# A change to a kernel

A Trainium2 kernel in Tile. Each change is traced through the code before it is run; then its result is given, and at the end why.

## The reference

~~~python
import numpy as np
import jax
import jax.numpy as jnp
def _softmax(x, axis=-1):
    return jax.nn.softmax(x, axis=axis)
def _gelu(x):
    return jax.nn.gelu(x, approximate=True)
def _silu(x):
    return jax.nn.silu(x)
def _sigmoid(x):
    return jax.nn.sigmoid(x)
def _layernorm(x, axis=-1, eps=1e-05):
    m = jnp.mean(x, axis=axis, keepdims=True)
    v = jnp.var(x, axis=axis, keepdims=True)
    return (x - m) / jnp.sqrt(v + eps)
def _scatter_add(tgt, idx, src, axis=0):
    return tgt.at[idx].add(src)
def _segment_sum(src, seg, n):
    return jax.ops.segment_sum(src, seg, n)
kernel_name = 'mk_gnn_preln_d1_gnn_r8_98e71b'
def setup_inputs(seed: int=0):
    np.random.seed(seed)
    _w = jnp.asarray
    def _rec_inputs():
        import jax
        import jax.numpy as jnp
        _gk = jax.random.key(seed)
        x = -0.0005121 + 1.001 * jax.random.normal(jax.random.fold_in(_gk, 1), (12500, 64), jnp.float32)
        _s = jax.random.randint(jax.random.fold_in(_gk, 2), (100000,), 0, 12500, jnp.int32)
        _d = jax.random.randint(jax.random.fold_in(_gk, 3), (100000,), 0, 12500, jnp.int32)
        _loop = jnp.arange(12500, dtype=jnp.int32)
        src = jnp.concatenate([_s, _d, _loop])
        dst = jnp.concatenate([_d, _s, _loop])
        _o = jnp.argsort(dst, stable=True)
        src = src[_o]
        dst = dst[_o]
        edge_weight1 = jax.random.uniform(jax.random.fold_in(_gk, 12), (212500, 1), jnp.float32, 0.0, 0.999999)
        return (x, src, dst, edge_weight1)
    x, src, dst, edge_weight1 = _rec_inputs()
    def _L0_gnn_setup():
        import jax, jax.numpy as jnp
        import numpy as np
        N_NODES = 6250
        N_EDGES = 100000
        NODE_NF = 64
        HIDDEN_NF = 128
        def _linear_params(key, fan_in, fan_out):
            kw, kb = jax.random.split(key)
            bound = 1.0 / np.sqrt(fan_in)
            W = jax.random.uniform(kw, (fan_in, fan_out), minval=-bound, maxval=bound, dtype=jnp.float32)
            b = jax.random.uniform(kb, (fan_out,), minval=-bound, maxval=bound, dtype=jnp.float32)
            return (W, b)
        key = jax.random.key(seed)
        ks = jax.random.split(key, 8)
        h = jax.random.normal(ks[0], (N_NODES, NODE_NF), dtype=jnp.float32)
        row = jax.random.randint(ks[1], (N_EDGES,), 0, N_NODES)
        col = jax.random.randint(ks[2], (N_EDGES,), 0, N_NODES)
        dist = jax.random.uniform(ks[3], (N_EDGES, 1), dtype=jnp.float32)
        eW1, eb1 = _linear_params(ks[4], 2 * NODE_NF + 1, HIDDEN_NF)
        eW2, eb2 = _linear_params(ks[5], HIDDEN_NF, HIDDEN_NF)
        nW1, nb1 = _linear_params(ks[6], HIDDEN_NF + NODE_NF, HIDDEN_NF)
        nW2, nb2 = _linear_params(ks[7], HIDDEN_NF, NODE_NF)
        return {'h': h, 'row': row, 'col': col, 'dist': dist, 'eW1': eW1, 'eb1': eb1, 'eW2': eW2, 'eb2': eb2, 'nW1': nW1, 'nb1': nb1, 'nW2': nW2, 'nb2': nb2}
    _L0_gnn_all = _L0_gnn_setup()
    _L0_gnn_in = {k: v for k, v in _L0_gnn_all.items() if k in ('eW1', 'eb1', 'eW2', 'eb2', 'nW1', 'nb1', 'nW2', 'nb2')}
    del _L0_gnn_all
    return {'x': x, 'src': src, 'dst': dst, 'edge_weight1': edge_weight1, 'L0_gnn_eW1': _L0_gnn_in['eW1'], 'L0_gnn_eb1': _L0_gnn_in['eb1'], 'L0_gnn_eW2': _L0_gnn_in['eW2'], 'L0_gnn_eb2': _L0_gnn_in['eb2'], 'L0_gnn_nW1': _L0_gnn_in['nW1'], 'L0_gnn_nb1': _L0_gnn_in['nb1'], 'L0_gnn_nW2': _L0_gnn_in['nW2'], 'L0_gnn_nb2': _L0_gnn_in['nb2']}
def reference(x, src, dst, edge_weight1, L0_gnn_eW1, L0_gnn_eb1, L0_gnn_eW2, L0_gnn_eb2, L0_gnn_nW1, L0_gnn_nb1, L0_gnn_nW2, L0_gnn_nb2):
    import jax
    import jax.numpy as jnp
    def _L0_gnn_ref(h, row, col, dist, eW1, eb1, eW2, eb2, nW1, nb1, nW2, nb2):
        import jax, jax.numpy as jnp
        import numpy as np
        N_NODES = 6250
        N_EDGES = 100000
        NODE_NF = 64
        HIDDEN_NF = 128
        def _linear_params(key, fan_in, fan_out):
            kw, kb = jax.random.split(key)
            bound = 1.0 / np.sqrt(fan_in)
            W = jax.random.uniform(kw, (fan_in, fan_out), minval=-bound, maxval=bound, dtype=jnp.float32)
            b = jax.random.uniform(kb, (fan_out,), minval=-bound, maxval=bound, dtype=jnp.float32)
            return (W, b)
        edge_in = jnp.concatenate([h[row], h[col], dist], axis=1)
        e = jax.nn.silu(edge_in @ eW1 + eb1)
        e = jax.nn.silu(e @ eW2 + eb2)
        agg = jax.ops.segment_sum(e, row, num_segments=h.shape[0])
        node_in = jnp.concatenate([h, agg], axis=1)
        out = jax.nn.silu(node_in @ nW1 + nb1) @ nW2 + nb2
        return out
    h = jnp.maximum(_layernorm(x, axis=-1), 0.0)
    x = x + _L0_gnn_ref(h, src, dst, edge_weight1, L0_gnn_eW1, L0_gnn_eb1, L0_gnn_eW2, L0_gnn_eb2, L0_gnn_nW1, L0_gnn_nb1, L0_gnn_nW2, L0_gnn_nb2)
    return x
_drawn_inputs = setup_inputs
def setup_inputs(seed=0):
    import zlib
    import numpy as np
    out = dict(_drawn_inputs(seed))
    spreads = {}
    factors = {'edge_weight1': 43.543, 'L0_gnn_eb1': 2.706, 'L0_gnn_nb1': 4.602}
    for name, (base, spread) in spreads.items():
        noise = np.random.default_rng([zlib.crc32(name.encode()), seed]).standard_normal(out[name].shape)
        drawn = base * np.exp(spread * noise) if base else spread * noise
        out[name] = jnp.asarray(drawn.astype(out[name].dtype))
    for name, factor in factors.items():
        out[name] = (out[name] * factor).astype(out[name].dtype)
    return out
~~~

## The kernel

This version passes the check below. Parts that the changes do not touch are left out, as marked.

~~~python
import itertools
from contextlib import ExitStack
import concourse.bass as bass
import concourse.tile as tile
from concourse import mybir
from concourse._compat import with_exitstack
from concourse.masks import make_identity
F32 = mybir.dt.float32
F32R = mybir.dt.float32r
F16 = mybir.dt.float16
BF16 = mybir.dt.bfloat16
I32 = mybir.dt.int32
AF = mybir.ActivationFunctionType
OP = mybir.AluOpType
# ... lines 15 to 17 left out
P = 128
L = 125
WL = 60
STEP = 25
SPAN = 3 * STEP + WL
FEW = 12
HB = 64
BLK = 1024
HALF = BLK // 2
TB = BLK // P
PAIR = 2 * BLK
G = 4
W = 144
# ... lines 31 to 33 left out
ENDS = [P * sum(n for n, _, _ in LEVELS[: w + 1]) for w in range(len(LEVELS))]
SURE = [end - spare for end, (_, _, spare) in zip(ENDS, LEVELS)]
ROWS = ENDS[-1]
CAP = ROWS // P
FIRST = 4
ZP, ZB = 96, 5
# ... lines 40 to 43 left out
def rows_of(ap, parts):
    return bass.AP(tensor=ap.tensor, offset=ap.offset, ap=[[0, parts], [1, ap.shape[-1]]])
def halves(ap):
    return ap.bitcast(F32R)
@with_exitstack
def tile_gnn(ctx: ExitStack, tc: tile.TileContext, x, src, dst, ew, eW1, eb1, eW2, eb2, nW1, nb1, nW2, nb2, out):
    nc = tc.nc
    N, D = x.shape
    H = eW2.shape[0]
    E = src.shape[0]
    assert D == 64 and H == P and N % L == 0
    NB = N // L
    assert NB % G == 0 and NB <= P
    NP = -(-E // PAIR)
# ... lines 58 to 63 stand in the diff
    zeros = const.tile([ZP, P * G * W // ZP], F32, name="zeros")
    nc.gpsimd.memset(zeros, 0.0)
    quads = q[: NB * ROWS, :].rearrange("(b s) w -> b (s w)", s=G * ROWS)
    fills = [
        (w, B, r)
        for w, (_, _, spare) in enumerate(LEVELS)
# ... lines 70 to 74 left out
    def fill(w, B, r):
        part = quads[B : B + ZB, r * G * W : min(r + P, ENDS[w]) * G * W].rearrange("b (r n) -> r b n", r=ZP)
        i = nc.scalar.dma_start(part, zeros[:, None, : part.shape[-1]].to_broadcast(list(part.shape))).ins
        for group in ("rows", "loads"):
            tc.declare_no_dep(i, group=group, reason="rows of ranks that lie before the empty slots")
        tc.add_to_no_dep_group(f"fills{w}", i)
        filled[w].append(i.name)
    def rows16(dma, to, of):
# ... lines 83 to 89 stand in the diff
    fp1 = feeding.enter_context(tc.tile_pool(name="fp1", bufs=1, side="right"))
    lp = listing.enter_context(tc.tile_pool(name="lists", bufs=1, side="right"))
    xss = [fp1.tile([P, CH, D], F32, name=f"xs{i}") for i in range(3)]
    x0 = lp.tile([P, NE, D], F32, name="x0")
# ... lines 94 to 154 stand in the diff
    w1n = const.tile([P, H], F32, name="w1n")
# ... lines 156 to 161 stand in the diff
    nc.vector.tensor_scalar(plus, part, HB - 0.5, None, op0=OP.is_gt)
    nc.vector.scalar_tensor_tensor(same, plus, -float(HB), part, op0=OP.mult, op1=OP.add)
    row = const.tile([P, 2], F32, name="row")
    nc.vector.tensor_copy(row[:, 0:1], same)
    nc.vector.tensor_scalar(row[:, 1:2], plus, float(STEP), None, op0=OP.mult)
    nc.vector.tensor_scalar(plus, same, float(WL + 2), None, op0=OP.is_equal)
# ... lines 168 to 174 stand in the diff
    nc.vector.tensor_scalar(since, diff, 0.5, float(G), op0=OP.is_lt, op1=OP.mult)
    earlier = const.tile([P, TB, TB], BF16, name="earlier")
# ... lines 177 to 186 stand in the diff
    rowsD = const.tile([P, NT, 2, HALF], BF16, name="rowsD")
    tb0 = dram.tile([P * NE, 2 * H], F32, name="tb0")
    tb00 = dram.tile([P * G, 2 * H], F32, name="tb00")
    ta_buckets, tb_buckets = (t.rearrange("(l b) f -> l b f", b=NB) for t in (ta, tb))
    def product(s, hr, ps, tag, to):
        abs_ = []
        for a in range(2):
# ... lines 194 to 216 stand in the diff
            for g in range(2):
                nc.gpsimd.dma_start(win[at : at + 3, g, a], three2)
    for xs in xss:
        nc.gpsimd.memset(xs, 0.0)
    w2 = const.tile([P, H], F32, name="w2")
    w1g = const.tile([P, H], F32, name="w1g")
    w2n = const.tile([P, D], F32, name="w2n")
    nb1c = const.tile([P, 1], F32, name="nb1c")
    nb2b = const.tile([P, D], F32, name="nb2b")
# ... lines 226 to 232 left out
        nc.gpsimd.dma_start(nb1c, bass.AP(tensor=nb1.tensor, offset=nb1.offset, ap=[[1, P], [1, 1]]))
# ... lines 234 to 245 left out
    def nodes(B, xr, zo, ps, sb, tag, bank=None, then=()):
# ... lines 247 to 263 left out
        os_ = sb.tile([L, G, D], F32, name="os")
        nc.vector.tensor_tensor(os_, o, xr, op=OP.add)
        for more in then:
            nc.vector.tensor_copy(bank, more())
        yield
        rows16(nc.sync.dma_start, out_rows[:, b : b + G, :], os_)
    NQ, NA, NO = 4, 3, 5
    ld = ctx.enter_context(tc.tile_pool(name="ld", bufs=3))
    wk = ctx.enter_context(tc.tile_pool(name="wk", bufs=2))
# ... lines 273 to 287 stand in the diff
        nc.tensor.matmul(misc, before, none[:, 0:1].to_broadcast([P, G * P]), start=True, stop=True)
        nc.vector.tensor_scalar(numbers, nodes1[:, :NB], -1.0, None, op0=OP.add)
        nc.vector.tensor_copy(spots, nodes1)
        zone = const.tile([P, NB], F32, name="zone")
        nc.vector.tensor_scalar(zone, nodes1[:, :NB], -(0.5 + G / 2), 1.0 / G, op0=OP.add, op1=OP.mult)
# ... lines 293 to 312 stand in the diff
        def spread(s):
            if s < nblocks:
                p, g = s // 2, s % 2
# ... lines 316 to 322 stand in the diff
                table, end = (tb0, NE * P) if s < EARLY else (tb, NB * P)
                if s < 2 * FIRST_PAIRS:
                    table, end = tb00, G * P
                assert s < EARLY or len(done_b) == NB // G
                if g == 0:
                    of = identb[:, p % HB :: HB][:, :, None].to_broadcast([P, 2, HB])
                    nc.scalar.copy(sels[p % NW].rearrange("p (a m) -> p a m", a=2), of)
                    at = nc.sync.value_load(base_i[:, p : p + 1], min_val=0, max_val=end - SPAN)
                    for a in range(2):
                        rows = table[bass.ds(at, SPAN), :]
                        of = [[2 * H, WL], [4 * STEP * H, 2], [1, 2 * H]]
# ... lines 334 to 340 stand in the diff
            for _ in before_count.pop(s, ()):
                pass
            win, pick = blk[s]
            p, g = s // 2, s % 2
            def picked():
                bc = lists.pop(s)
                nc.vector.scalar_tensor_tensor(halves(pick), bc, same, extras[p % 2][:, g], op0=OP.is_equal, op1=OP.add)
            n = min(BLK, E - s * BLK)
            mine = bkt[:, g * TB : (g + 1) * TB, p]
# ... lines 350 to 354 left out
            for k, m, at in shape:
                if k * m:
                    nc.vector.tensor_tensor(
                        oh[:k, at : at + m],
                        numbers[:k, None, :].to_broadcast([k, m, NB]),
                        mine[:k, at : at + m, None].to_broadcast([k, m, NB]),
                        op=OP.is_equal,
                    )
            each = wk.tile([P, NB], BF16, name="each")
            with nc.allow_low_precision("whole numbers up to eight"):
                nc.vector.tensor_reduce(each, oh.rearrange("p t b -> p b t"), AX.X, OP.add)
            spread(s)
            yield
            if s:
# ... lines 369 to 376 stand in the diff
            nc.vector.tensor_tensor(
                alike, mine[:, :, None].to_broadcast(wide), mine[:, None, :].to_broadcast(wide), op=OP.is_equal
            )
            nc.vector.tensor_tensor(terms[:, :, NB:], alike, earlier, op=OP.mult)
            yield
            nc.vector.tensor_tensor(terms[:, :, :NB], oh, upto[:, None, :].to_broadcast([P, TB, NB]), op=OP.mult)
            rank = wk.tile([P, TB], F32, name="rank")
            nc.vector.tensor_reduce(rank, terms, AX.X, OP.add)
# ... lines 385 to 392 stand in the diff
            limits = [(SURE[w] + 0.1, OP.is_gt) for w in ready_at if s + 1 == ready_at[w]]
            closed = s + 1 == nblocks or needed[s + 1] != needed[s]
            if closed:
                limits.append((SURE[needed[s]] - 0.1, OP.is_lt))
            if s + 1 == nblocks:
                limits.append((ROWS + 0.1, OP.is_gt))
            for limit, op in limits:
                u = wk.tile([1, NB + 1], F32, name="u")
                nc.vector.tensor_tensor(u[:, :NB], upto[:1], zone[:1], op=OP.subtract)
# ... lines 402 to 414 left out
        def send(s):
            p, g = s // 2, s % 2
            win, pick = blk.pop(s)
# ... lines 418 to 420 left out
            to = ranked.pop(s)
            places = locE[:, g * TB : (g + 1) * TB, p].rearrange("p (a i t) -> p i t a", a=2, i=2)
            for i in range(2):
# ... lines 424 to 440 left out
                for ts, k in same:
                    at = places[:, i, ts, :k]
                    nc.scalar.copy(qs[:, ts, :k, H:], at[:, :, :, None].to_broadcast(list(at.shape) + [W - H]))
                for a in range(2):
                    for t in range(2 * i, 2 * i + 2):
# ... lines 446 to 460 left out
                            for zeroed in filled[w] if s >= ready_at[w] else []:
                                tc.add_manual_dep(ins, zeroed, AFTER)
                        tc.add_to_no_dep_group("rows", ins)
                        tc.add_to_no_dep_group(f"rows{needed[s]}", ins)
                        last_rows[s] = ins
                yield
        last_rows = {}
        def send_all(s0, s1):
            for s in range(s0, s1):
                load(s + 2)
# ... lines 471 to 477 stand in the diff
                    pending[needed[s]] -= j == PIECES - 1
                    yield
                if s + 1 == nblocks:
                    pending[needed[s]] -= 1
                    yield
        batches = [(w, B, n) for w, (n, _, _) in enumerate(LEVELS) for B in range(NB // G)]
        steps = [(w, B, n, g) for w, B, n in batches for g in range(n)]
        PIECES = 1 + TB // G
        pending = [needed.count(w) for w in range(len(LEVELS))]
# ... lines 487 to 489 left out
        def fetch(i):
# ... lines 491 to 494 left out
            at = B * G * ROWS + G * (ENDS[c] - n * P)
# ... lines 496 to 516 left out
        def of(k):
# ... lines 518 to 529 left out
        def s_pt(k):
# ... lines 531 to 537 left out
            for b, same in itertools.groupby(range(G), lambda t: tiles[t][1]):
                same = list(same)
                cols = slice(same[0], same[-1] + 1)
                for i in range(2):
                    nc.tensor.matmul(
# ... lines 543 to 547 left out
                        skip_group_check=True,
# ... lines 549 to 593 left out
        def s_add(k):
# ... lines 595 to 603 left out
            if c == len(LEVELS) - 1:
# ... lines 605 to 607 left out
                tails.append(nodes(B, *node_in[B], mm, ndp[1], "mm", bank, then))
        tails, node_in = [], {}
        turn = [
            (s_pt, 1), (s_add, -2), None, (s_bias, 1), (s_p2, 0), (s_one, 3), None, (s_turn, 2), (s_one_t, 2), None, (s_seg, -1), None,
        ]
        hooks = sum(1 for s in turn if s is None)
        def norm(xs, n):
            xs = xs[:, :n, :]
            wide = [P, n, D]
# ... lines 617 to 623 stand in the diff
            var = fp.tile([P, NE], F32, name="var")[:, :n]
            nc.vector.tensor_reduce(var, xs, AX.X, OP.add)
            nc.vector.tensor_scalar(var, var, 1.0 / D, EPS, op0=OP.mult, op1=OP.add)
            nc.scalar.activation(var, var, AF.Sqrt)
            yield
            nc.vector.reciprocal(var, var)
            nc.vector.scalar_tensor_tensor(xs, cen, 0.0, var[:, :, None].to_broadcast(wide), op0=OP.max, op1=OP.mult)
            yield
        def turned(xs, g):
            ht = mm.tile([P, G // 2, P], F32, name="ht", tag="mm")
            for i in range(G // 2):
                nc.tensor.transpose(
                    ht[:, i, :], xs[:, g + 2 * i : g + 2 * i + 2, :].rearrange("p j d -> p (j d)"), ident
                )
            hr = fp.tile([P, G // 2, P], F32, name="hr")
            nc.scalar.copy(hr, ht)
            return hr
        def first_rows(g):
# ... lines 642 to 648 stand in the diff
            for to in ([tb00.rearrange("(p j) f -> p j f", j=G)] if g == 0 else []) + [rows]:
                nc.sync.dma_start(to, got.rearrange("p g k h -> p g (k h)"))
            yield
        def loaded(b0, n, xs):
            for part_ in (slice(0, 112), slice(112, L)):
                nc.sync.dma_start(xs[part_, :n, :], x_rows[part_, b0 : b0 + n, :])
            yield
        def normed(b0, n, xs):
            yield from norm(xs, n)
            yield
            ready.add(b0)
        def products(b0, g, xs):
            assert b0 in ready
            b = b0 + g
# ... lines 663 to 669 stand in the diff
                half = slice(a * D, (a + 1) * D)
                nc.tensor.matmul(zo[a], w1n[half, :], hr[half, :, :L], start=True, stop=True)
            for a in range(2):
                nc.scalar.copy(zos.rearrange("p (i a l) -> p i a l", a=2, l=L)[:, :, a], zo[a])
            yield
            nc.sync.dma_start(own[:, b // G, :], zos)
# ... lines 676 to 682 stand in the diff
            yield
        def turns(todo, width):
            todo, doing = [x if type(x) is tuple else (None, x) for x in todo], []
            while todo or doing:
                if todo and len(doing) < width and (todo[0][0] is None or todo[0][0] in ready):
                    doing.append(todo.pop(0)[1])
                for d in list(doing):
                    if next(d, 0) == 0:
# ... lines 691 to 699 stand in the diff
            )
            nc.vector.tensor_scalar(
# ... lines 702 to 727 stand in the diff
            yield
            nc.vector.tensor_scalar(t[:, of], sf[:, of], 0.5 - NB / 2, 1.0 / NB, op0=OP.add, op1=OP.mult)
            nc.vector.tensor_scalar(t[:, of], t[:, of], float(3 * 2**22), None, op0=OP.add)
            nc.vector.tensor_scalar(t[:, of], t[:, of], -float(3 * 2**22), None, op0=OP.add)
# ... lines 732 to 749 stand in the diff
            fv, low = f.rearrange("p t g e -> p (t g) e"), lo.rearrange("p t g -> p (t g)")
            for i, (op, sign, limit) in enumerate(((OP.max, 1.0, WL - 0.5), (OP.min, -1.0, 0.5))):
                for j in range(2 * NT):
                    nc.vector.tensor_reduce(ends[:, i, j : j + 1], fv[:, j : j + 1, :], AX.X, op)
                    yield
                nc.vector.tensor_tensor(ends[:, i, :], ends[:, i, :], low, op=OP.subtract)
                nc.vector.tensor_scalar(ends[:, i, :], ends[:, i, :], sign, limit, op0=OP.mult, op1=OP.is_gt)
                yield
            nc.vector.tensor_reduce(bad[:, 0:1], ends.rearrange("p i g -> p (i g)"), AX.X, OP.max)
            yield
        def groups():
            starts = list(range(0, NB, CH))
            size = lambda b0: min(CH, NB - b0)
            of = [(b0, size(b0), xss[i % len(xss)]) for i, b0 in enumerate(starts)]
            todo = [loaded(*of[0]), loaded(*of[1]), normed(*of[0])]
            for i, b0 in enumerate(starts):
                if i + 2 < len(starts):
                    todo.append((b0, loaded(*of[i + 2])))
                todo += [(b0, products(b0, g, of[i][2])) for g in range(0, size(b0), G)]
                if i + 1 < len(starts):
                    todo.insert(len(todo) - size(b0) // G + 1, normed(*of[i + 1]))
            return todo
# ... lines 772 to 812 stand in the diff
        lda = work.enter_context(tc.tile_pool(name="lda", bufs=NA))
        ones_ = work.enter_context(tc.tile_pool(name="ones", bufs=NO))
        ndp = []
        pieces = send_all(2 * FIRST, nblocks)
        LEAD = 3 * PIECES
        total = PIECES * (nblocks - 2 * FIRST)
        goal_of = lambda w: min(PIECES * (LEVELS[w][1] - 2 * FIRST) + LEAD, total)
# ... lines 820 to 828 left out
        first = -3
# ... lines 830 to 838 left out
        at = 0
        ending = [(s_add, -2), (s_seg, -1), None, None, (s_add, -1), None, None]
        for k in range(first, len(steps) + 1):
            for s in turn if k < len(steps) else ending:
                if s is None:
                    w, _, n, g = steps[min(max(k, 0), len(steps) - 1)]
# ... lines 845 to 873 left out
    with tc.If(flag > 0):
        general_sums(tc, N, E, NB, H, src, dst, ew, ta, tb, aggT, eW1[2 * D : 2 * D + 1, :], eb1, w2, ident, ones, eb2r, part)
        with tc.tile_pool(name="fin", bufs=2) as fin, tc.tile_pool(name="fps", bufs=4, space=PSUM) as fps:
# ... lines 877 to 879 left out
def general_sums(tc, N, E, NB, H, src, dst, ew, ta, tb, aggT, w1d_row, eb1, w2, ident, ones, eb2r, part):
# ... lines 881 to 883 left out
    with ExitStack() as ctx:
        gd = ctx.enter_context(tc.tile_pool(name="gd", bufs=1, space=DRAM))
        gc = ctx.enter_context(tc.tile_pool(name="gc", bufs=1))
        gw = ctx.enter_context(tc.tile_pool(name="gw", bufs=1))
# ... lines 888 to 900 left out
        before = gc.tile([P, P], F32, name="before")
        nc.vector.tensor_scalar(before, diff, 0.0, None, op0=OP.is_lt)
        spare = gc.tile([P, 1], F32, name="spare")
        nc.vector.tensor_scalar(spare, part, float(N), None, op0=OP.add)
        def tile_of(at, n):
# ... lines 906 to 915 left out
            for k, (idx, table) in enumerate(((si, ta[:]), (di, tb[:]))):
                got = gw.tile([P, 2 * H], F32, name=f"got{k}")
# ... lines 918 to 925 left out
            sf = gw.tile([P, 1], F32, name="gsf")
# ... lines 927 to 935 left out
            to = gw.tile([P, 1], F32, name="gto")
# ... lines 937 to 951 left out
            add = gw.tile([P, H], F32, name="gadd")
# ... lines 953 to 994 left out
~~~

## The check

Each version is built for the chip and then run in the instruction-level simulator with its race detector on. The run must end, and the outputs must be finite and agree with the reference within bounds. A version can fail by a data race, a semaphore race, a deadlock, NaN or inf, wrong values, a read of memory that it has not written, or a refusal by the build. The simulator fills memory that was never written with NaN and refuses most reads of bytes that still belong to an earlier tile. Tile gives a tile its slot at its first write; tiles of one tag take their slots in the order in which the code first writes them, while other ready work may be reordered; a deadlock over slots is found when the kernel is built.

## Change 1, to the kernel above

~~~diff
--- before.py
+++ after.py
@@ -58,6 +58,12 @@
     LAST = E - (NP - 1) * PAIR
     PAD = PAIR - LAST
     assert LEVELS[-1][1] == -(-E // BLK) and PAD < BLK and PAD % FEW == 0 and (-PAD) % HALF >= FEW
+    work = ExitStack()
+    work.enter_context(
+        tc.manual_schedule(
+            engines={mybir.EngineType.PE, mybir.EngineType.DVE, mybir.EngineType.Activation, mybir.EngineType.SP}
+        )
+    )
     const = ctx.enter_context(tc.tile_pool(name="const", bufs=1))
     dram = ctx.enter_context(tc.tile_pool(name="dram", bufs=1, space=DRAM))
     q = dram.tile([(NB * CAP + 1) * P, W], F32, name="q")
@@ -83,7 +89,7 @@
         for part in (slice(0, 112), slice(112, L)):
             dma(to[part], of[part])
     CH = 12
-    NE, EARLY, FIRST_PAIRS = 16, 30, 2
+    NE, EARLY, FIRST_PAIRS = 16, 30, 3
     x_rows = x.rearrange("(l b) d -> l b d", b=NB)
     feeding, listing = ExitStack(), ExitStack()
     fp = feeding.enter_context(tc.tile_pool(name="fp", bufs=3, side="right"))
@@ -94,61 +100,16 @@
     srcR = lp.tile([NP, PAIR], I32, name="srcR")
     NT = -(-NP // HB)
     dstR = lp.tile([P, NT, 2, HALF], I32, name="dstR")
-    firstR = lp.tile([P, NT], I32, name="firstR")
     sf, t = (lp.tile([NP, PAIR], F32, name=n) for n in ("sf", "t"))
     f = lp.tile([P, NT, 2, HALF], F32, name="f")
     lo = lp.tile([P, NT, 2], F32, name="lo")
     ewR, ewH = (lp.tile([NP, PAIR], F32, name=n) for n in ("ewR", "ewH"))
-    nc.vector.memset(srcR[96:NP, LAST:], N)
-    nc.vector.memset(ewR[96:NP, LAST:], 0.0)
-    nc.vector.memset(firstR, 0)
-    for a in range(2):
-        nc.vector.memset(dstR[a * HB + HB // 2 : (a + 1) * HB, NT - 1], (2 + a) * STEP)
-    ones = const.tile([1, P], F32, name="ones")
-    nc.vector.memset(ones, 1.0)
-    warm = const.tile([1, 1], F32, name="warm")
-    nc.scalar.activation(warm, ones[:, 0:1], AF.Sqrt)
-    for j0, j1 in ((0, G), (G, NE)):
-        nc.sync.dma_start(x0[:, j0:j1], x[j0 * P : j1 * P, :].rearrange("(p j) d -> p j d", j=j1 - j0))
-    vec = lambda v, lo_, n, m: bass.AP(tensor=v.tensor, offset=v.offset + lo_, ap=[[m, n], [1, m]])
-    three = lp.tile([3, H], F32, name="three")
-    three2 = lp.tile([3, 2, H], F32, name="three2")
-    nc.scalar.dma_start(three[0:2, :], rows_of(eW1[2 * D : 2 * D + 1, :], 2))
-    nc.scalar.dma_start(three[2:3, :], rows_of(eb1, 1))
-    for to, v, queue in ((srcR, src, nc.sync), (ewR, ew, nc.scalar)):
-        for p0, p1 in ((0, 96), (96, NP - 1)):
-            queue.dma_start(to[p0:p1, :], vec(v, p0 * PAIR, p1 - p0, PAIR))
-        queue.dma_start(to[NP - 1 : NP, :LAST], vec(v, (NP - 1) * PAIR, 1, LAST))
-    shown = lambda p0, n, lo_, dims: bass.AP(tensor=dst.tensor, offset=dst.offset + p0 * PAIR + lo_, ap=[[PAIR, n]] + dims)
-    MORE = LAST - BLK - HALF
-    for T in range(NT):
-        for a in range(2):
-            whole = min(HB, NP - T * HB) - (a == 1 and T == NT - 1)
-            for n0, n1 in ((0, HB // 2), (HB // 2, HB)):
-                n1 = min(n1, whole)
-                of = shown(T * HB + n0, n1 - n0, a * HALF, [[BLK, 2], [1, HALF]])
-                nc.sync.dma_start(dstR[a * HB + n0 : a * HB + n1, T], of)
-            n = min(HB, NP - T * HB)
-            nc.scalar.dma_start(firstR[a * HB : a * HB + n, T : T + 1], shown(T * HB, n, 0, [[1, 1]]))
-    at = HB + NP - 1 - (NT - 1) * HB
-    nc.sync.dma_start(dstR[at : at + 1, NT - 1, 0], shown(NP - 1, 1, HALF, [[1, HALF]]))
-    nc.sync.dma_start(dstR[at : at + 1, NT - 1, 1, :MORE], shown(NP - 1, 1, BLK + HALF, [[1, MORE]]))
-    last = bass.AP(tensor=dst.tensor, offset=dst.offset + E - FEW, ap=[[PAD, 1], [0, PAD // FEW], [1, FEW]])
-    nc.scalar.dma_start(dstR[at : at + 1, NT - 1, 1, MORE:].rearrange("p (r e) -> p r e", e=FEW), last)
     ident = const.tile([P, P], F32, name="ident")
     make_identity(nc, ident)
-    identb = const.tile([P, P], BF16, name="identb")
-    nc.vector.tensor_copy(identb, ident)
     part_i = const.tile([P, 1], I32, name="part_i")
     nc.gpsimd.iota(part_i, pattern=[[0, 1]], base=0, channel_multiplier=1)
-    part = const.tile([P, 1], F32, name="part")
-    nc.vector.tensor_copy(part, part_i)
-    part1 = const.tile([P, 1], F32, name="part1")
-    nc.vector.tensor_scalar(part1, part, 1.0, None, op0=OP.add)
     nodes_i = const.tile([P, L], I32, name="nodes_i")
     nc.gpsimd.iota(nodes_i, pattern=[[1, L]], base=1, channel_multiplier=0)
-    nodes1 = const.tile([P, L], F32, name="nodes1")
-    nc.vector.tensor_copy(nodes1, nodes_i)
     diff = const.tile([P, P], I32, name="diff")
     nc.gpsimd.iota(diff, pattern=[[1, P]], base=0, channel_multiplier=-1)
     w1 = const.tile([P, 2, H], F32, name="w1")
@@ -156,6 +117,60 @@
     for a in range(2):
         half = slice(a * D, (a + 1) * D)
         nc.gpsimd.dma_start(w1[half, :, :], eW1[: 2 * D, :].rearrange("(s k) f -> k s f", s=2))
+    NW = 3
+    wins = [const.tile([P, 2, 2, 2, H], F32, name=f"win{i}") for i in range(NW)]
+    sels = [const.tile([P, P], BF16, name=f"sel{i}") for i in range(NW)]
+    nc.gpsimd.memset(wins[0], 0.0)
+    nc.gpsimd.memset(srcR[96:NP, LAST:], N)
+    nc.gpsimd.memset(ewR[96:NP, LAST:], 0.0)
+    for a in range(2):
+        for g in range(2):
+            nc.gpsimd.memset(dstR[a * HB + HB // 2 : (a + 1) * HB, NT - 1, g], (a + 2 * g) * STEP)
+    for win in wins[1:]:
+        nc.gpsimd.memset(win, 0.0)
+    vec = lambda v, lo_, n, m: bass.AP(tensor=v.tensor, offset=v.offset + lo_, ap=[[PAIR, n], [1, m]])
+    MORE = LAST - BLK - HALF
+    def load_x0(j0, j1):
+        nc.sync.dma_start(x0[:, j0:j1], x[j0 * P : j1 * P, :].rearrange("(p j) d -> p j d", j=j1 - j0))
+    def load_sources(h):
+        at = h * BLK
+        for p0, p1, n in ((0, 96, BLK), (96, NP - 1, BLK), (NP - 1, NP, min(BLK, LAST - at))):
+            nc.sync.dma_start(srcR[p0:p1, at : at + n], vec(src, p0 * PAIR + at, p1 - p0, n))
+    def load_weights():
+        for p0, p1, n in ((0, 96, PAIR), (96, NP - 1, PAIR), (NP - 1, NP, LAST)):
+            nc.sync.dma_start(ewR[p0:p1, :n], vec(ew, p0 * PAIR, p1 - p0, n))
+    def load_destinations(T):
+        n, end = min(HB, NP - T * HB), T == NT - 1
+        for a in range(2):
+            for g in range(2):
+                at = g * BLK + a * HALF
+                whole = n - (end and a == 1 and g == 1)
+                nc.sync.dma_start(dstR[a * HB : a * HB + whole, T, g], vec(dst, T * HB * PAIR + at, whole, HALF))
+        if end:
+            at = HB + n - 1
+            nc.sync.dma_start(dstR[at : at + 1, T, 1, :MORE], vec(dst, (NP - 1) * PAIR + BLK + HALF, 1, MORE))
+            last = bass.AP(tensor=dst.tensor, offset=dst.offset + E - FEW, ap=[[PAD, 1], [0, PAD // FEW], [1, FEW]])
+            nc.sync.dma_start(dstR[at : at + 1, T, 1, MORE:].rearrange("p (r e) -> p r e", e=FEW), last)
+    three = lp.tile([3, H], F32, name="three")
+    three2 = lp.tile([3, 2, H], F32, name="three2")
+    ew0 = lp.tile([2 * 2, HALF], F32, name="ew0")
+    ew0s = [lp.tile([2 * 2, HALF], F32, name=f"ew0{i}") for i in range(2)]
+    nc.scalar.dma_start(three[0:2, :], rows_of(eW1[2 * D : 2 * D + 1, :], 2))
+    nc.scalar.dma_start(three[2:3, :], rows_of(eb1, 1))
+    nc.scalar.dma_start(ew0, bass.AP(tensor=ew.tensor, offset=ew.offset, ap=[[HALF, 4], [1, HALF]]))
+    load_x0(0, G)
+    load_destinations(0)
+    load_sources(0)
+    ones = const.tile([1, P], F32, name="ones")
+    nc.vector.memset(ones, 1.0)
+    warm = const.tile([1, 1], F32, name="warm")
+    nc.scalar.activation(warm, ones[:, 0:1], AF.Sqrt)
+    none = const.tile([P, NB], BF16, name="none")
+    nc.vector.memset(none, 0.0)
+    bad = const.tile([P, 2], F32, name="bad")
+    nc.vector.memset(bad, 0.0)
+    part = const.tile([P, 1], F32, name="part")
+    nc.vector.tensor_copy(part, part_i)
     flag_i = const.tile([1, 1], I32, name="flag_i")
     same = const.tile([P, 1], F32, name="same")
     plus = const.tile([P, 1], F32, name="plus")
@@ -168,7 +183,19 @@
     nc.vector.scalar_tensor_tensor(same, plus, -1e6, same, op0=OP.mult, op1=OP.add)
     extras = [const.tile([P, 2, HALF], F32, name=f"extra{i}") for i in range(2)]
     for extra in extras:
-        nc.vector.tensor_copy(extra, plus[:, :, None].to_broadcast([P, 2, HALF]))
+        nc.scalar.copy(extra, plus[:, :, None].to_broadcast([P, 2, HALF]))
+    twice = lp.tile([P, P], F32, name="twice")
+    nc.vector.tensor_copy(
+        twice.rearrange("k (a m) -> k a m", a=2), ident[:, None, :HB].to_broadcast([P, 2, HB])
+    )
+    nodes1 = const.tile([P, L], F32, name="nodes1")
+    nc.vector.tensor_copy(nodes1, nodes_i)
+    identb = const.tile([P, P], BF16, name="identb")
+    nc.vector.tensor_copy(identb, ident)
+    less = const.tile([P, P], F32, name="less")
+    nc.vector.tensor_scalar(halves(less), ident, -1.0, None, op0=OP.mult)
+    part1 = const.tile([P, 1], F32, name="part1")
+    nc.vector.tensor_scalar(part1, part, 1.0, None, op0=OP.add)
     before = const.tile([P, P], BF16, name="before")
     nc.vector.tensor_scalar(before, diff, 0.5, float(G), op0=OP.is_gt, op1=OP.mult)
     since = const.tile([P, P], BF16, name="since")
@@ -177,10 +204,6 @@
     nc.vector.memset(earlier, 0.0)
     for j in range(1, TB):
         nc.vector.memset(earlier[:, j, :j], float(G))
-    none = const.tile([P, NB], BF16, name="none")
-    nc.vector.memset(none, 0.0)
-    bad = const.tile([P, 2], F32, name="bad")
-    nc.vector.memset(bad, 0.0)
     ta = dram.tile([P * NB, 2 * H], F32, name="ta")
     tb = dram.tile([P * NB, 2 * H], F32, name="tb")
     ews = dram.tile([2, NP, 2, 2, HALF], F32, name="ews")
@@ -194,23 +217,23 @@
             half = slice(a * D, (a + 1) * D)
             ab = ps.tile([P, G // 2, H], F32, name="ab", tag=tag)
             for i in range(G // 2):
-                nc.tensor.matmul(ab[:, i], hr[half, i, :], w1[half, s, :], start=True, stop=True)
+                nc.tensor.matmul(
+                    ab[:, i], hr[half, i, :], w1[half, s, :], start=i == 0, stop=False, skip_group_check=True
+                )
             abs_.append(ab)
         to = to.rearrange("l (i a) k h -> l a k i h", a=2)
         for a in range(2):
             nc.scalar.copy(halves(to[:, a, 0]), abs_[a])
-        yield
         for a in range(2):
-            nc.vector.tensor_tensor(to[:, a, 1], abs_[a], to[:, a, 0], op=OP.subtract)
+            nc.tensor.matmul(
+                abs_[a], halves(less), halves(to[:, a, 0]), start=False, stop=True, skip_group_check=True
+            )
+        for a in range(2):
+            nc.scalar.copy(halves(to[:, a, 1]), abs_[a])
     own = dram.tile([P, NB // G, G * L], F32, name="own")
     bkt = const.tile([P, 2 * TB, NP], BF16, name="bkt")
     locE = const.tile([P, 2 * TB, NP], BF16, name="locE")
     base_i = const.tile([1, NT * HB], I32, name="base_i")
-    NW = 3
-    wins = [const.tile([P, 2, 2, 2, H], F32, name=f"win{i}") for i in range(NW)]
-    sels = [const.tile([P, P], BF16, name=f"sel{i}") for i in range(NW)]
-    for win in wins:
-        nc.vector.memset(win, 0.0)
     def last_rows_of(win):
         for a in range(2):
             at = a * HB + WL
@@ -273,15 +296,10 @@
     cnt = ctx.enter_context(tc.tile_pool(name="cnt", bufs=1))
     qsp = ctx.enter_context(tc.tile_pool(name="qs", bufs=8))
     top = ctx.enter_context(tc.tile_pool(name="to", bufs=6))
-    with ExitStack() as work:
+    with work:
         mm = work.enter_context(tc.tile_pool(name="mm", bufs=4, space=PSUM))
         p2p = work.enter_context(tc.tile_pool(name="p2", bufs=2, space=PSUM))
         sgp = work.enter_context(tc.tile_pool(name="sg", bufs=1, space=PSUM))
-        work.enter_context(
-            tc.manual_schedule(
-                engines={mybir.EngineType.PE, mybir.EngineType.DVE, mybir.EngineType.Activation, mybir.EngineType.SP}
-            )
-        )
         misc = sgp.tile([P, G * P], F32, name="misc")
         upto, numbers, spots = misc[:, :NB], misc[:, NB : 2 * NB], misc[:, 2 * NB : 2 * NB + L]
         bank = misc[:, : G * L]
@@ -293,20 +311,13 @@
         nc.vector.tensor_scalar(zone, zone, float(3 * 2**22), None, op0=OP.add)
         nc.vector.tensor_scalar(zone, zone, -float(3 * 2**22), None, op0=OP.add)
         nc.vector.scalar_tensor_tensor(zone, zone, float(ROWS * G - G), numbers, op0=OP.mult, op1=OP.add)
-        nc.vector.tensor_copy(upto, zone)
         blk, lists, ranked, summed = {}, {}, {}, {}
         nblocks = -(-E // BLK)
         needed = [min(w for w, (_, end, _) in enumerate(LEVELS) if s < end) for s in range(nblocks)]
         def load_rows(s):
             if s < nblocks:
                 p, g = s // 2, s % 2
-                if s == 0:
-                    for i, v in enumerate((ewH, ewR)):
-                        for a in range(2):
-                            at = a * HB + WL + i
-                            of = v[0:1].rearrange("p (g a e) -> p g a e", g=2, a=2)[:, :, a]
-                            nc.sync.dma_start(extras[0][at : at + 1], of)
-                elif g == 0:
+                if g == 0:
                     for a in range(2):
                         at = a * HB + WL
                         nc.sync.dma_start(extras[p % 2][at : at + 2], ews[:, p, :, a])
@@ -316,7 +327,7 @@
                 bc = mm.tile([P, HALF], F32, name="bc", tag="mm")
                 nc.tensor.matmul(bc, sels[p % NW], rowsD[:, p // HB, g], start=True, stop=True)
                 lists[s] = bc
-        def load(s):
+        def load(s, rows=True):
             if s < nblocks:
                 p, g = s // 2, s % 2
                 win = wins[p % NW]
@@ -334,7 +345,8 @@
                         of = bass.AP(tensor=rows.tensor, offset=rows.offset + 2 * a * STEP * H, ap=of)
                         nc.sync.dma_start(win[a * HB : a * HB + WL, :, a].rearrange("p g k h -> p g (k h)"), of)
                 blk[s] = [win[:, g], ld.tile([P, HALF], F32, name="pick")]
-            load_rows(s + 1)
+            if rows:
+                load_rows(s + 1)
         def count(s):
             if s >= nblocks:
                 return
@@ -369,8 +381,7 @@
                 counted(s - 1)
             nc.tensor.matmul(upto, before, each, start=False, stop=True, skip_group_check=True)
             summed[s] = each
-            if s:
-                picked()
+            picked()
             terms = cnt.tile([P, TB, NB + TB], F32, name="terms")
             alike = cnt.tile([P, TB, TB], BF16, name="alike")
             wide = [P, TB, TB]
@@ -385,8 +396,6 @@
             to = top.tile([P, TB], I32, name="to")
             nc.vector.tensor_scalar(to[:, : -(-n // P)], rank[:, : -(-n // P)], float(NB * ROWS), None, op0=OP.min)
             ranked[s] = to
-            if not s:
-                picked()
             yield
         def counted(s):
             nc.tensor.matmul(upto, since, summed.pop(s), start=False, stop=True, skip_group_check=True)
@@ -471,7 +480,10 @@
                 i, rest = divmod(s - FILL0, FILL_EACH)
                 if rest == 0 and 0 <= i < len(fills):
                     fill(*fills[i])
-                for j, _ in enumerate(itertools.zip_longest(send(s), count(s + 1))):
+                if s == 0:
+                    for _ in send(s):
+                        pass
+                for j, _ in enumerate(itertools.zip_longest(send(s) if s else (), count(s + 1))):
                     if s + 1 == nblocks and j == 1:
                         counted(s)
                         flagged()
@@ -617,7 +629,7 @@
             mean = fp.tile([P, NE], F32, name="mean")[:, :n]
             nc.vector.tensor_reduce(mean, xs, AX.X, OP.add)
             nc.vector.tensor_scalar(mean, mean, 1.0 / D, None, op0=OP.mult)
-            cen = fp1.tile([P, NE, D], F32, name="cen")[:, :n]
+            cen = fp1.tile([P, CH, D], F32, name="cen")[:, :n]
             nc.vector.tensor_tensor(cen, xs, mean[:, :, None].to_broadcast(wide), op=OP.subtract)
             nc.scalar.activation(xs, cen, AF.Square)
             yield
@@ -642,7 +654,7 @@
             hr = turned(x0, g)
             yield
             got = fp.tile([P, G, 2, H], F32, name="got", tag="rows")
-            yield from product(1, hr, mm, "mm", got)
+            product(1, hr, mm, "mm", got)
             yield
             j0, j1 = (0, G) if g == 0 else (G, NE)
             rows = tb0[j0 * P : j1 * P, :].rearrange("(p j) f -> p j f", j=j1 - j0)[:, g - j0 : g - j0 + G, :]
@@ -663,7 +675,7 @@
             hr = turned(xs, g)
             yield
             rows_a = fp.tile([P, G, 2, H], F32, name="rows_a", tag="rows")
-            yield from product(0, hr, mm, "mm", rows_a)
+            product(0, hr, mm, "mm", rows_a)
             zos = fp1.tile([P, G * L], F32, name=f"zos{b // G % 2}")
             zo = [mm.tile([P, G // 2, L], F32, name="zo", tag="mm") for _ in range(2)]
             for a in range(2):
@@ -676,7 +688,7 @@
             nc.sync.dma_start(ta_buckets[:, b : b + G, :], rows_a.rearrange("p g k h -> p g (k h)"))
             done_a.append(b // G)
             got = fp.tile([P, G, 2, H], F32, name="got", tag="rows")
-            yield from product(1, hr, mm, "mm", got)
+            product(1, hr, mm, "mm", got)
             yield
             nc.sync.dma_start(tb_buckets[:, b : b + G, :], got.rearrange("p g k h -> p g (k h)"))
             done_b.append(b // G)
@@ -691,9 +703,9 @@
                         doing.remove(d)
                     else:
                         yield
-        def destinations():
-            lim = lp.tile([P, NT], F32, name="lim")
-            more = lp.tile([P, 1], F32, name="more")
+        lim = lp.tile([P, NT], F32, name="lim")
+        more = lp.tile([P, 1], F32, name="more")
+        def limits():
             nc.vector.memset(lim, float(NB * P - SPAN))
             nc.vector.tensor_scalar(
                 lim[:, 0:1], row[:, 0:1], EARLY / 2 - 0.5, float((NB - NE) * P), op0=OP.is_gt, op1=OP.mult
@@ -702,26 +714,25 @@
                 more, row[:, 0:1], FIRST_PAIRS - 0.5, float((NE - G) * P), op0=OP.is_gt, op1=OP.mult
             )
             nc.vector.scalar_tensor_tensor(lim[:, 0:1], lim[:, 0:1], float(G * P - SPAN), more, op0=OP.add, op1=OP.add)
-            yield
-            nc.scalar.copy(f[:, 0], dstR[:, 0])
-            yield
-            base = lp.tile([P, NT], F32, name="base")
-            nc.vector.tensor_copy(base, firstR)
-            nc.vector.tensor_tensor(base, base, lim, op=OP.min)
-            lot = mm.tile([1, NT, P], F32, name="lot", tag="mm")
-            for T in range(NT):
-                nc.tensor.transpose(lot[:, T, :], base[:, T : T + 1], ident)
-            nc.vector.tensor_scalar(lo[:, :, 0], base, row[:, 1:2], None, op0=OP.add)
-            nc.vector.tensor_scalar(lo[:, :, 1], lo[:, :, 0], float(2 * STEP), None, op0=OP.add)
-            yield
-            nc.scalar.copy(base_i.rearrange("p (t r) -> p t r", r=HB), lot[:, :, :HB])
-            for T in range(NT):
-                if T:
-                    nc.scalar.copy(f[:, T], dstR[:, T])
-                nc.vector.tensor_tensor(
-                    rowsD[:, T], f[:, T], lo[:, T, :, None].to_broadcast([P, 2, HALF]), op=OP.subtract
-                )
-                yield
+        def destinations(T):
+            firstf = fp.tile([P, 1], F32, name="firstf")
+            nc.scalar.copy(firstf, dstR[:, T, 0, 0:1])
+            first = mm.tile([P, 1], F32, name="first", tag="mm")
+            nc.tensor.matmul(first, twice, firstf, start=True, stop=True)
+            yield
+            base = fp.tile([P, 1], F32, name="base")
+            nc.vector.tensor_tensor(base, first, lim[:, T : T + 1], op=OP.min)
+            lot = mm.tile([1, P], F32, name="lot", tag="mm")
+            nc.tensor.transpose(lot, base, ident)
+            nc.vector.tensor_scalar(lo[:, T, 0:1], base, row[:, 1:2], None, op0=OP.add)
+            nc.vector.tensor_scalar(lo[:, T, 1:2], lo[:, T, 0:1], float(2 * STEP), None, op0=OP.add)
+            yield
+            nc.scalar.copy(base_i[:, T * HB : (T + 1) * HB], lot[:, :HB])
+            yield
+            nc.scalar.copy(f[:, T], dstR[:, T])
+            yield
+            nc.vector.tensor_tensor(rowsD[:, T], f[:, T], lo[:, T, :, None].to_broadcast([P, 2, HALF]), op=OP.subtract)
+            yield
         def sources(h):
             of = slice(h * BLK, (h + 1) * BLK)
             nc.scalar.copy(sf[:, of], srcR[:, of])
@@ -732,18 +743,25 @@
             yield
             nc.vector.scalar_tensor_tensor(sf[:, of], t[:, of], -float(NB), sf[:, of], op0=OP.mult, op1=OP.add)
             yield
-            for v, to in ((sf, bkt), (t, locE)):
+            for v, to in ((t, locE), (sf, bkt)):
                 for k0 in range(h * TB, (h + 1) * TB, 4):
                     tr = mm.tile([P, 4, NP], F32, name="tr", tag="mm")
                     for k in range(4):
                         nc.tensor.transpose(tr[:, k, :], v[:, (k0 + k) * P : (k0 + k + 1) * P], ident[:NP, :NP])
                     nc.scalar.add(to[:, k0 : k0 + 4, :], tr, 1.0 if to is locE else 0.0)
                     yield
+        def first_weights():
+            nc.scalar.copy(halves(ew0s[0]), ew0)
+            yield
+            nc.vector.tensor_tensor(ew0s[1], ew0, ew0s[0], op=OP.subtract)
+            for i in range(2):
+                nc.scalar.dma_start(ews[i, 0].rearrange("g a e -> (g a) e"), ew0s[i])
+            yield
         def edge_weights():
-            nc.scalar.copy(halves(ewH), ewR)
-            nc.gpsimd.tensor_tensor(ewR, ewR, ewH, op=OP.subtract)
+            nc.vector.tensor_tensor(ewR, ewR, ewH, op=OP.subtract)
             for i, v in enumerate((ewH, ewR)):
-                nc.gpsimd.dma_start(ews[i], v.rearrange("p (g a e) -> p g a e", g=2, a=2))
+                nc.scalar.dma_start(ews[i, 1:], v[1:].rearrange("p (g a e) -> p g a e", g=2, a=2))
+            pass
             yield
         def checks():
             ends = lp.tile([P, 2, 2 * NT], F32, name="ends")
@@ -772,41 +790,47 @@
         done_a, done_b, ready = [], [], set()
         with listing:
             todo = groups()
-            lists_, rows_, src0, src1, weights = destinations(), norm(x0, NE), sources(0), sources(1), edge_weights()
+            lists_, rows_, src0, src1 = destinations(0), norm(x0[:, :G], G), sources(0), sources(1)
             made = [first_rows(g) for g in range(0, NE, G)]
-            before_count = {1: src1}
-            count0 = count(0)
-            next(lists_)
-            next(rows_)
-            next(src0)
+            before_count = {1: src1, 2: edge_weights()}
+            firstw = first_weights()
             nc.vector.tensor_copy(halves(three2[:, 0, :]), three)
             nc.vector.tensor_tensor(three2[:, 1, :], three, three2[:, 0, :], op=OP.subtract)
             last_rows_of(wins[0])
-            order = [rows_, rows_, made[0], src0, made[0], src0, weights, lists_, made[0], made[0], src0, src0, lists_]
-            order += [lists_, src0, src0]
+            limits()
+            order = [rows_, lists_, rows_, firstw, lists_, src0, rows_, made[0], src0, firstw, lists_, made[0], src0]
+            order += [lists_, made[0], lists_]
             for part_ in order:
                 next(part_)
+            nc.vector.tensor_copy(upto, zone)
             load(0)
             load_rows(0)
-            for part_ in (count0, lists_, src1, count0):
-                next(part_)
+            load(1, rows=False)
+            load_sources(1)
+            load_weights()
+            for _ in src0:
+                pass
+            for _ in count(0):
+                pass
+            load_destinations(1)
+            load_x0(G, NE)
+            for _ in range(2):
+                list(todo.pop(0))
             for win in wins[1:]:
                 last_rows_of(win)
             later_weights()
+            rest = turns(todo, 3)
+            feed = itertools.chain(norm(x0[:, G:], NE - G), turns(made[1:], 2), destinations(1))
+            feed = itertools.chain(feed, itertools.islice(rest, 40), checks(), rest)
+            for i, _ in enumerate(send_all(0, 2 * FIRST)):
+                if i == 0:
+                    nc.scalar.copy(halves(ewH), ewR)
+                for _ in range(0 if i < PIECES else 2 if i < 2 * PIECES else 4):
+                    next(feed, None)
             for _ in range(2):
                 p2 = p2p.tile([P, G, H], F32, name="p2")
                 nc.tensor.matmul(p2, ones, b2f[0:1], start=True, stop=True)
                 nc.scalar.copy(b2f, p2)
-            for _ in count0:
-                pass
-            for _ in range(2):
-                list(todo.pop(0))
-            load(1)
-            rest = turns(todo, 3)
-            feed = itertools.chain(turns(made[1:], 2), itertools.islice(rest, 40), checks(), rest)
-            for i, _ in enumerate(send_all(0, 2 * FIRST)):
-                for _ in range(2 if i < PIECES else 4):
-                    next(feed, None)
         aggp = ctx.enter_context(tc.tile_pool(name="aggp", bufs=1))
         aggT = aggp.tile([P, NB, L], F32, name="aggT")
         ld2 = work.enter_context(tc.tile_pool(name="ld2", bufs=NQ))
~~~

### Trace

**Step 1, the hunks in order.**
- `manual_schedule` is entered on a `work` ExitStack near the top.
- `FIRST_PAIRS` goes 2 to 3, which touches `tb00`, `lim` and `value_load`.
- `firstR` goes. Loads become functions: `load_x0`, `load_sources`, `load_weights`, `load_destinations`. Memsets move to gpsimd. `ew0`, `ew0s`, `twice` and `less` are new.
- `extras` is filled by `nc.scalar.copy`.
- `product` makes its residual on TensorE in PSUM tag `mm` and is no longer a generator.
- `load_rows` loses its `s == 0` branch. `load` gains `rows=True`.
- `picked()` has one place.
- `send_all` drains `send(0)` before `count(1)`.
- `norm` narrows `cen` to `CH`.
- `destinations(T)` works per T. `sources` fills `locE` first.
- `first_weights` writes `ews[:, 0]`. `edge_weights` writes `ews[:, 1:]` and holds a bare `pass`.
- The opening order is rewritten.

**Step 2, constants.** E = 212500, so NP = 104, LAST = 1556, PAD = 492, NT = 2, NB = 100 and nblocks = 208. MORE = 1556 - 1536 = 20, and 492 + 20 = 512, so the last row's final half is filled completely.

**Step 3, destination rows.** For T = 1, n = 40. Rows 0 to 39 of each half are loaded; for a = 1, g = 1 only 39 are, and row 39 comes from the MORE and `last` copies. The memsets start at partitions 32 and 96, and cover rows 40 to 63. Their value `(a + 2 * g) * STEP` equals `lo` there: base 0, plus `row[:, 1]` = 25a, plus 50g. So `rowsD` is 0 in padded rows and nothing is unwritten.

**Step 4, `first`.** `twice[k, a*64+m]` is `ident[k, m]`, so `first[a*64+m] = firstf[m]`, which is the first destination of pair m in both halves. `firstf` is written for all 128 partitions. This replaces `firstR` correctly.

**Step 5, FIRST_PAIRS = 3.** `tb00` has 512 rows, and base is at most 512 - 135 = 377. Pair 2 begins near node 2 * 2048 / 17 = 241. `lim` uses 2.5 as its threshold, and `load` uses `s < 6`. The two agree.

**Step 6, `product`.** The first matmul has `start=i == 0`. The Trainium skill's PSUM page says that this clears the bank's written bits in the quadrants touched. The i = 1 columns then find clear bits and overwrite. The `less` matmul finds set bits and adds minus the rounded part. ScalarE reads `abs_` before and after, ordered by tile dependencies. The operands lie in SBUF and the outputs in PSUM, as matmul needs, and by the steps above the arithmetic holds.

**Step 7, opening order.** `lists_` is advanced at places 2, 5, 11, 14 and 16, which is five of its five yields. `rows_` is advanced three times and `made[0]` three times, so `tb00` is written before `load(0)`. `firstw` is advanced twice, so `ews[:, 0]` is written before `load_rows(0)` reads it. `load(0)` also calls `load_rows(1)`, which copies nothing for g = 1.

**Step 8, the name `rows` inside `load`.** For g == 0 the line `rows = table[bass.ds(at, SPAN), :]` rebinds the parameter. `if rows:` then tests an access pattern. A false value there would only skip `load_rows` of an odd block, which does nothing. This is harmless unless truth testing itself raises, which the printed lines do not show.

**Step 9, who loads the weight rows of pair 1?** `load_rows(2)` is the call that fills `extras[1]`. It comes only from `load(1)`. The changed opening calls `load(1, rows=False)`, so it is skipped. `send_all(0, 8)` begins with `load(s + 2)` = `load(2)`, which calls `load_rows(3)`: g = 1, no copy. Then s = 1 gives `load(3)` and `load_rows(4)`. `edge_weights` ends in `pass` and `yield` with no load. No printed line calls `load_rows(2)`.

So in `count(2)` and `count(3)`, `extras[1]` still has `plus` at rows 60, 61, 124 and 125, which is 0 there. The distance term of 2048 edges vanishes. With weights up to 43.5 and eW1 entries up to about 0.088, the affected sums are plainly wrong.

**Step 10, is `ews` written before pair 2 is read?** `before_count = {1: src1, 2: edge_weights()}` places the write of `ews[i, 1:]` at the first advance of `count(2)`. That generator is advanced in `send_all` at s = 1, inside the zip of `send(1)` and `count(s + 1)`.

The same trip first ran `load(s + 2)` = `load(3)`. There g = 1, so `rows` is still True and `load_rows(4)` runs: p = 2, g = 0. It issues `nc.sync.dma_start(extras[0][at : at + 2], ews[:, 2, :, a])`. In code order only `ews[:, 0]` exists, from `first_weights`. Tile orders the later write after this read, so no schedule can deliver the data first. SP is also manually scheduled in code order, but the write is issued by ACT, so that alone does not order the two.

**Step 11, can anything run `edge_weights` earlier?** Its object is held only in `before_count`. At s = 0 only `count(1)` runs, which pops `src1`. `halves(ewH)` is copied at i == 0, after `count(1)`'s first advance. `feed` has `norm`, `turns`, `destinations(1)`, `checks` and `rest`, none of which touches `ews`. The read of pair 2 is therefore of never-written DRAM, which the simulator holds as NaN. If it were let through, `picked()` of block 4 would add NaN into `pick`.

**Step 12, remaining places.** `destinations(1)` fills `rowsD[:, 1]` through `feed` long before pair 64. `cen` at CH = 12 covers n = 4, n = 12 (NE - G) and the groups. `limits()` does not clash with the list `limits`, which is local to another function. `srcR` and `ewR` tails are set by gpsimd before their loads, ordered by overlap; `vec` strides by PAIR correctly. `manual_schedule` now spans the setup; the engines' code order there shows no cycle.

**Step 13, weighing.** Two faults stand. The missing `load_rows(2)` yields finite but wrong sums for pair 1. The copy of `ews[:, 2]` ahead of its only writer is certain on every schedule, and is met at s = 1 before any output is compared. The forecast is a refusal of, or report on, a read of unwritten memory; NaN downstream or wrong values are the nearest alternatives.

Verdict before the run: it reads memory that it has not written, or goes out of bounds (chance of passing: 4 in 100).

### Result

The version produced NaN or inf.

~~~text
NonfiniteError: ews_181 has 2048 nan elements, 100%
~~~

## Trying a fix

Steps 10 and 11 found this fault: 2048 elements are the 2 * 2 * 512 of `ews[:, 2, :, a]`, all unwritten when `load_rows(4)` reads them. Step 9 names the companion omission, `load_rows(2)`. The writer must precede both reads, so it moves into block 0's trips.

~~~diff
--- before.py
+++ after.py
@@ -762,5 +762,5 @@
             for i, v in enumerate((ewH, ewR)):
                 nc.scalar.dma_start(ews[i, 1:], v[1:].rearrange("p (g a e) -> p g a e", g=2, a=2))
-            pass
+            load_rows(2)
             yield
         def checks():
@@ -793,5 +793,5 @@
             lists_, rows_, src0, src1 = destinations(0), norm(x0[:, :G], G), sources(0), sources(1)
             made = [first_rows(g) for g in range(0, NE, G)]
-            before_count = {1: src1, 2: edge_weights()}
+            before_count = {1: src1}
             firstw = first_weights()
             nc.vector.tensor_copy(halves(three2[:, 0, :]), three)
@@ -826,4 +826,6 @@
                 if i == 0:
                     nc.scalar.copy(halves(ewH), ewR)
+                if i == 1:
+                    next(edge_weights())
                 for _ in range(0 if i < PIECES else 2 if i < 2 * PIECES else 4):
                     next(feed, None)
~~~

At i == 1 block 0 is still current: `ewH` was copied at i == 0, and `load(3)` comes only with s = 1. Both `ews[i, 1:]` writes therefore precede the reads of pairs 1 and 2, and `extras[1]` is filled before `count(2)`. SP now waits on ACT and DVE work that needs only earlier SP loads, so no cycle appears. A hidden second fault in the reordered opening remains the main risk. Chance of passing: 87 in 100.

The patched version passed the check.

The pass confirms that issuing `edge_weights()` in block 0's trips removes the NaN; it does not test the `load_rows(2)` hunk alone, and nothing ran on a chip. The patch cures the fault and gives up only the later place of the writes, inside `count(2)`. i == 2 would also precede `load(3)`. The forecast's "needs only earlier SP loads" is false: the subtract also waits for `nc.gpsimd.memset(ewR[96:NP, LAST:], 0.0)`.

## Why change 1 failed

The deciding rule comes from the code and the check: the write of the bytes that a read takes must stand before that read in the code, since Tile keeps code order on the same bytes and the simulator fills memory that was never written with NaN. Before the change, `weights` stood in `order` ahead of `load(0)`, and `load(1)` fetched pair 1.

A chip (not run) would be harmed too: pair 2 would take stale DRAM bytes as weights, and pair 1 would lose its distance term.

The trace in hindsight. The cause was reached; step 13 expected first a refusal or report of an unwritten read and named NaN as the nearest alternative, which is what came. Steps 10 and 11 decided it, and both hold. The doubt in step 8 about testing an access pattern with `if rows:` is settled as far as the build, which did not raise. Step 9's second fault, the missing `load_rows(2)`, was not shown by the failing run; the patched version adds that call.

To carry over. When a change moves the writer of a staging buffer later, for example into a generator, list every prefetch that reads the buffer and find which trip issues each, including those that run one or two blocks ahead; then check that a skipped prefetch is issued again somewhere.
